# A change to a kernel

A Trainium2 kernel in raw Bass. Each change is traced through the code before it is run; then its result is given, and at the end why.

## The kernel

This version passes the check below. Parts that the changes do not touch are left out, as marked.

~~~python
from contextlib import ExitStack
import concourse.bass as bass
from concourse import mybir
ALU = mybir.AluOpType
ACT = mybir.ActivationFunctionType
AXX = mybir.AxisListType.X
F32 = mybir.dt.float32
# ... lines 8 to 13 stand in the diff
DT = 64
HID = 1024
KT = D // P
HH = H // KT
NP = H // 2
DE = DH + 1
NT = 2
TC = NT * P
NCH = NB * S // TC
CB = TC // S
NI = NT * KT
NJ = HID // P
# ... lines 26 to 29 left out
CHAIN = 3 + 3 * NEWTON
ROOT_SEED = 0x5F3759DF
WCOL = {w: 512 * n for n, w in enumerate(["k0", "q0", "v0", "o0", "k1", "q1", "v1", "o1"])}
WCOL["gate"], WCOL["hid"], WCOL["out"] = 4096, 4096 + 2 * HID, 4096 + 4 * HID
WBLK = 512
NWB = (4096 + 6 * HID) // WBLK
# ... lines 36 to 45 stand in the diff
        eng.wait_ge(s, count)
def build(nc, a, out):
    ctx = ExitStack()
    with ctx:
        def sb(name, shape, dt=F32):
            return ctx.enter_context(nc.sbuf_tensor(name, shape, dt))
        def sem(name):
            return ctx.enter_context(nc.semaphore(name))
        ps = ctx.enter_context(nc.psum_tensor("ps", [P, 8, 512], F32))
        mod_dram = nc.dram_tensor("mod_rows_dram", [NB, 2 * D], F32, kind="Internal").ap()
        w_stage = sb("w_stage", [P, NSTAGE, WBLK])
        w_hi = sb("w_hi", [P, NWB * WBLK], F32R)
        w_lo = sb("w_lo", [P, NWB * WBLK], F32R)
        ident = sb("ident", [P, P])
        seq_sel = sb("seq_sel", [S, P], F32R)
        mask_u8 = sb("mask_u8", [S, S], U8)
# ... lines 62 to 84 stand in the diff
        probs_T = sb("probs_T", [P, 2, 4 * P])
        inv_sum = sb("inv_sum", [P, H])
        o_row = sb("o_row", [P, NT, D])
# ... lines 88 to 98 stand in the diff
        root = sb("root", [P, 3, NT])
        root_i = sb("root_i", [P, NT], I32)
        root_a = sb("root_a", [P, NT])
        root_b = sb("root_b", [P, NT])
# ... lines 103 to 115 stand in the diff
        ident_ready, v_ones_set = sem("ident_ready"), sem("v_ones_set")
        sel_ready, mask_ready = sem("sel_ready"), sem("mask_ready")
# ... lines 118 to 124 stand in the diff
        scores_ready, max_ready, max_clamped = sem("scores_ready"), sem("max_ready"), sem("max_clamped")
        shifted_ready, probs_ready = sem("shifted_ready"), sem("probs_ready")
        pT_ready, pT_copied = sem("pT_ready"), sem("pT_copied")
        pv_ready, inv_ready, o_ready = sem("pv_ready"), sem("inv_ready"), sem("o_ready")
        oT_ready, o_hi_ready, o_lo_ready = sem("oT_ready"), sem("o_hi_ready"), sem("o_lo_ready")
# ... lines 130 to 136 stand in the diff
        xs_gb_ready = [sem(f"xs_gb_ready{n}") for n in range(2)]
        ff_hi_ready, ff_lo_ready = sem("ff_hi_ready"), sem("ff_lo_ready")
        gu_ready, tanh_ready, gate_ready = sem("gu_ready"), sem("tanh_ready"), sem("gate_ready")
        h_ready, h_hi_ready, h_lo_ready = sem("h_ready"), sem("h_hi_ready"), sem("h_lo_ready")
        acc_ready, res_ready = sem("acc_ready"), sem("res_ready")
        block = ctx.enter_context(nc.Block())
        CONSTS = (
# ... lines 144 to 151 stand in the diff
            return t.rearrange("p k (b s) -> p k b s", s=S)
        def mod_of(which, c):
            return modT[:, which, :, bass.ds(c * CB, CB)].unsqueeze(3).to_broadcast([P, KT, CB, S])
        def w_parts(name, k, c0, n, width=D):
            at = WCOL[name] + k * width + c0
            return w_hi[:, at:at + n], w_lo[:, at:at + n]
        @block.sync
        def _(sp):
            def load_w(n):
                wait(sp, w_hi_done, n - NSTAGE + 1)
# ... lines 162 to 178 stand in the diff
                for b in range(CB):
                    sp.dma_start(mod_tile[S * (b % 2):S * (b % 2) + S, b // 2, :],
                                 mod_dram[bass.ds(c * CB + b, 1)].rearrange("a n -> (a n)")
                                 .partition_broadcast(S)).then_inc(modtile_landed, 16)
# ... lines 183 to 295 stand in the diff
                wait(act, pT_ready, n - 1)
                act.activation(probs[:, i % 2, :], shifted[:, i % 2, :], ACT.Exp, scale=SCALE)\
                    .then_inc(probs_ready, 1)
# ... lines 299 to 303 left out
            def output_hi(c, l):
                act.wait_ge(oT_ready, 2 * c + l + 1)
                wait(act, y_ready, 2 * c + l)
                act.activation(o_hi[:], ps[:, OTB, :], ACT.Copy).then_inc(o_hi_ready, 1)
            def squares(src, n, waits, done):
                for s, count in waits:
                    wait(act, s, count)
                for t in range(NT):
                    ins = act.activation(sq_junk[:, t, :], src(t), ACT.Square,
                                         accum_out=sumsq[:, n, t:t + 1])
                ins.then_inc(done, 1)
# ... lines 315 to 319 left out
            def hidden_hi(f, j):
                act.wait_ge(h_ready, NJ * f + j + 1)
                act.activation(h_hi[:, j % 2, :], h_T[:, j % 2, :], ACT.Copy).then_inc(h_hi_ready, 1)
            def hidden(f, j):
# ... lines 324 to 371 stand in the diff
            dve.tensor_scalar(mask_neg[:], mask_u8[:].unsqueeze(1).to_broadcast([S, HH, S]), -BIG,
                              None, ALU.mult).then_inc(mask_ready, 1)
            dve.wait_ge(ident_ready, 1)
            dve.tensor_copy(seq_sel[:].rearrange("q (a r) -> q a r", a=2),
                            ident[0:S, 0:S].unsqueeze(1).to_broadcast([S, 2, S])).then_inc(sel_ready, 1)
# ... lines 377 to 379 left out
            dve.tensor_tensor(mod_rows[:, 0:D], ps[0:NB, 0, D:2 * D], bc_rows[:, D:2 * D], ALU.add)\
                .then_inc(mod_chain, 1)
            dve.wait_ge(mod_chain, 2)
            dve.scalar_tensor_tensor(out=mod_rows[:, 0:D], in0=mod_rows[:, 0:D], scalar=1.0,
                                     in1=rms_rows[:], op0=ALU.add, op1=ALU.mult).then_inc(mod_chain, 1)
            dve.wait_ge(mod_ready, 2)
            dve.tensor_tensor(modT[:].rearrange("p w k b -> p (w k) b"),
# ... lines 387 to 414 stand in the diff
                dve.wait_ge(max_ready, n + 1)
                if l == 0:
                    dve.tensor_scalar(row_max[:], row_max[:], -BIG / 2, None, ALU.max)\
                        .then_inc(max_clamped, 1)
                    dve.wait_ge(max_clamped, NI * c + i + 1)
# ... lines 420 to 423 left out
            def norm_output(c, l, t):
# ... lines 425 to 434 left out
            def output_lo(c, l):
                dve.wait_ge(o_hi_ready, 2 * c + l + 1)
                dve.tensor_tensor(o_lo[:].rearrange("p t k s -> p (t k s)"), ps[:, OTB, :],
                                  o_hi[:].rearrange("p t k s -> p (t k s)"), ALU.subtract)\
                    .then_inc(o_lo_ready, 1)
# ... lines 440 to 458 left out
            def modulate_y(c):
                inverse_root(c, 0, y_squared, c + 1)
                dve.wait_ge(modtile_landed, 16 * CB * (c + 1))
                wait(dve, x1_ready, c)
                for t in range(NT):
                    ins = dve.scalar_tensor_tensor(out=y_mod[:, t, :], in0=ps[:, YB, D * t:D * t + D],
                                                   scalar=root[:, 0, t:t + 1], in1=mod_tile[:, t, 0:D],
                                                   op0=ALU.mult, op1=ALU.mult)
# ... lines 467 to 473 stand in the diff
            def norm_x(n, c):
                inverse_root(c, 1 + n, x_squared, 2 * c + n + 1)
                wait(dve, xsT_ready[n], c)
                for t in range(NT):
                    ins = dve.tensor_scalar(xs_row[n][:, t, :], (x1, x2)[n][:, t, :],
                                            root[:, 1 + n, t:t + 1], None, ALU.mult)
                ins.then_inc(xs_ready[n], 1)
            def gain_in(n, c):
                dve.wait_ge(xsT_ready[n], c + 1)
                wait(dve, xs_gb_ready[n], c)
                dve.tensor_tensor(by_seq(xs_g[n][:]),
                                  ps[:, XTB[n], :].rearrange("p (k b s) -> p k b s", k=KT, s=S),
                                  mod_of(2 * n, c), ALU.mult).then_inc(xs_g_ready[n], 1)
            def ff_input_lo(f):
                dve.wait_ge(ff_hi_ready, f + 1)
                dve.tensor_tensor(ff_lo[:], xs_gb[1][:], ff_hi[:], ALU.subtract).then_inc(ff_lo_ready, 1)
            def hidden(f, j):
                if f is None:
                    return
                n = NJ * f + j
# ... lines 494 to 566 stand in the diff
                terms = [(x[i], y[j]) for x, y in pairs for i, j in ((0, 0), (0, 1), (1, 0))]
                for n, (x, y) in enumerate(terms):
                    mm = pe.matmul(dst, x, y, start=first and n == 0, stop=last and n == len(terms) - 1,
# ... lines 570 to 591 stand in the diff
                t, m = divmod(i, KT)
# ... lines 593 to 607 stand in the diff
                n = NI * (2 * c + l) + i
                pe.wait_ge(probs_ready, n + 1)
                wait(pe, pT_copied, n)
                for j in range(4):
                    mm = pe.transpose(ps[:, PT, P * j:P * j + P], probs[:, i % 2, P * j:P * j + P], ident[:])
                mm.then_inc(pT_ready, 1)
# ... lines 614 to 628 stand in the diff
                for t in range(NT):
                    for k in range(KT):
                        at = P * (KT * t + k)
                        mm = pe.transpose(ps[:, OTB, at:at + P], o_row[:, t, P * k:P * k + P], ident[:])
                mm.then_inc(oT_ready, 1)
            def output_product(c, l):
# ... lines 635 to 637 left out
                for t in range(NT):
                    mm = split_product(ps[:, YB, D * t:D * t + D],
# ... lines 640 to 643 left out
            def transpose_normed(n, c):
                pe.wait_ge(xs_ready[n], c + 1)
                for k in range(KT):
                    for t in range(NT):
                        at = TC * k + P * t
                        mm = pe.transpose(ps[:, XTB[n], at:at + P], xs_row[n][:, t, P * k:P * k + P], ident[:])
                mm.then_inc(xsT_ready[n], 1)
            def hidden(f, j):
# ... lines 652 to 657 left out
                for n, name in enumerate(("gate", "hid")):
                    mm = split_product(ps[:, GU[j % 2], TC * n:TC * n + TC],
# ... lines 660 to 664 left out
            def hidden_out(f, j):
# ... lines 666 to 670 left out
                for t in range(NT):
                    rows = slice(P * t, P * t + P)
                    mm = split_product(ps[:, ACC, D * t:D * t + D],
                                       [((h_hi[:, j % 2, rows], h_lo[:, j % 2, rows]),
                                         w_parts("out", j, 0, D))],
# ... lines 676 to 725 stand in the diff
    from concourse.bass_utils import run_bass_kernel_spmd
# ... lines 727 to 735 left out
    arrays = {
# ... lines 737 to 741 left out
        "bc": np.asarray(inputs["L0_cond_bc"]),
        "rms": np.asarray(inputs["L0_cond_rms_scale"]),
# ... lines 744 to 750 stand in the diff
    aps = {n: nc.dram_tensor(f"in_{n}", v.shape, mybir.dt.from_np(v.dtype), kind="ExternalInput").ap()
# ... lines 752 to 756 left out
~~~

## The check

Each version is built for the chip and then run in the instruction-level simulator with its race detector on. The run must end, and the outputs must be finite and agree with the reference within bounds. A version can fail by a data race, a semaphore race, a deadlock, NaN or inf, wrong values, a read of memory that it has not written, or a refusal by the build. The simulator fills memory that was never written with NaN and refuses most reads of bytes that still belong to an earlier tile.

## Change 1, to the kernel above

~~~diff
--- before.py
+++ after.py
@@ -8,6 +8,7 @@
 F32R = mybir.dt.float32r
 I32 = mybir.dt.int32
 U8 = mybir.dt.uint8
+BF16 = mybir.dt.bfloat16
 P = 128
 NB, S, D = 32, 64, 256
 H, DH = 16, 16
@@ -36,10 +37,11 @@
 NSTAGE = 3
 GU = (0, 1)
 ACC = 2
-SC, PT = 3, 4
-OB = (5, 6)
-QB, KB, VB = 6, 7, 5
-OTB, YB = 7, 5
+SC = (3, 4)
+PT = 5
+OB = (6, 7)
+KB, QB, VB = 7, 6, 5
+OTB, YB = 5, 7
 XTB = (6, 0)
 def wait(eng, s, count):
     if not (isinstance(count, int) and count <= 0):
@@ -62,23 +64,18 @@
         mask_neg = sb("mask_neg", [S, HH, S], F32R)
         condT = sb("condT", [DT, NB])
         condT_silu = sb("condT_silu", [DT, NB])
-        wcT = sb("wcT", [DT, 2 * D])
-        bc_rows = sb("bc_rows", [NB, 2 * D])
-        rms_rows = sb("rms_rows", [NB, D])
-        mod_rows = sb("mod_rows", [NB, 2 * D])
-        modw = sb("modw", [DT, 4, D])
         modb = sb("modb", [P, 4 * KT])
         modT = sb("modT", [P, 4, KT, NB])
         x_T = sb("x_T", [P, KT, TC])
         x_row = sb("x_row", [P, NT, D])
-        in_hi = sb("in_hi", [P, KT, TC], F32R)
-        in_lo = sb("in_lo", [P, KT, TC], F32R)
+        in_hi = [sb(f"in_hi{l}", [P, KT, TC], F32R) for l in range(2)]
+        in_lo = [sb(f"in_lo{l}", [P, KT, TC], F32R) for l in range(2)]
         ff_hi = sb("ff_hi", [P, KT, TC], F32R)
         ff_lo = sb("ff_lo", [P, KT, TC], F32R)
-        q_T = sb("q_T", [P, KT, TC])
-        k_T = sb("k_T", [P, KT, TC])
-        k_diag = sb("k_diag", [P, KT, HH, TC])
-        v_pairs = sb("v_pairs", [P, NT, 2, NP, 2 * DE])
+        q_T = [sb(f"q_T{l}", [P, KT, TC]) for l in range(2)]
+        k_T = [sb(f"k_T{l}", [P, KT, TC]) for l in range(2)]
+        k_diag = [sb(f"k_diag{l}", [P, KT, HH, TC]) for l in range(2)]
+        v_pairs = [sb(f"v_pairs{l}", [P, NT, 2, NP, 2 * DE]) for l in range(2)]
         row_max = sb("row_max", [P, HH])
         shifted = sb("shifted", [P, 2, HH * S])
         probs = sb("probs", [P, 2, HH * S])
@@ -88,11 +85,10 @@
         o_hi = sb("o_hi", [P, NT, KT, P], F32R)
         o_lo = sb("o_lo", [P, NT, KT, P], F32R)
         mod_tile = sb("mod_tile", [P, NT, 2 * D])
-        x_shift = sb("x_shift", [P, NT, D])
         y_mod = sb("y_mod", [P, NT, D])
         x1 = sb("x1", [P, NT, D])
         x2 = sb("x2", [P, NT, D])
-        sq_junk = sb("sq_junk", [P, NT, D])
+        sq_junk = sb("sq_junk", [P, NT, D], BF16)
         sumsq = sb("sumsq", [P, 3, NT])
         mean_sq = sb("mean_sq", [P, NT])
         root_bits = sb("root_bits", [P, NT], I32)
@@ -103,13 +99,19 @@
         xs_row = [sb(f"xs_row{n}", [P, NT, D]) for n in range(2)]
         xs_g = [sb(f"xs_g{n}", [P, KT, TC]) for n in range(2)]
         xs_gb = [sb(f"xs_gb{n}", [P, KT, TC]) for n in range(2)]
-        gate_t = sb("gate_t", [P, 2, TC])
-        gate_s = sb("gate_s", [P, TC])
-        h_T = sb("h_T", [P, 2, TC])
+        gate_t = w_stage[:, 0, :].rearrange("p (j s) -> p j s", j=2)
+        h_T = w_stage[:, 1, :].rearrange("p (j s) -> p j s", j=2)
+        gate_s = w_stage[:, 2, 0:TC]
         h_hi = sb("h_hi", [P, 2, TC], F32R)
         h_lo = sb("h_lo", [P, 2, TC], F32R)
+        sum_next = sb("sum_next", [P, NT, D])
         res_sum = sb("res_sum", [P, NT, D])
         res = sb("res", [P, NT, D])
+        wcT = x2[0:DT].rearrange("p t f -> p (t f)")
+        bc_rows = sum_next[0:NB].rearrange("p t f -> p (t f)")
+        mod_rows = res_sum[0:NB].rearrange("p t f -> p (t f)")
+        rms_rows = res[0:NB, 0, :]
+        modw = [t[0:DT, k, :] for t in (xs_g[1], xs_gb[1]) for k in range(KT)]
         w_landed = [sem(f"w_landed{n}") for n in range(NSTAGE)]
         w_hi_done, w_lo_done = sem("w_hi_done"), sem("w_lo_done")
         consts_landed, pool_set = sem("consts_landed"), sem("pool_set")
@@ -118,7 +120,8 @@
         silu_ready, mod_ready = sem("silu_ready"), sem("mod_ready")
         mod_chain, modT_done, mod_stored = sem("mod_chain"), sem("modT_done"), sem("mod_stored")
         xT_landed, xrow_landed, modtile_landed = sem("xT_landed"), sem("xrow_landed"), sem("modtile_landed")
-        kdiag_landed, res_stored = sem("kdiag_landed"), sem("res_stored")
+        kdiag_landed = [sem(f"kdiag_landed{l}") for l in range(2)]
+        res_stored = sem("res_stored")
         in_hi_ready, in_lo_ready = sem("in_hi_ready"), sem("in_lo_ready")
         k_ready, q_ready, v_ready = sem("k_ready"), sem("q_ready"), sem("v_ready")
         k_copied, q_copied, v_copied = sem("k_copied"), sem("q_copied"), sem("v_copied")
@@ -130,7 +133,8 @@
         y_ready = sem("y_ready")
         y_squared, x_squared, newton = sem("y_squared"), sem("x_squared"), sem("newton")
         shift_ready, y_mod_ready = sem("shift_ready"), sem("y_mod_ready")
-        x1_ready, x2_ready, res_sum_ready = sem("x1_ready"), sem("x2_ready"), sem("res_sum_ready")
+        x1_ready, x2_ready = sem("x1_ready"), sem("x2_ready")
+        sum_ready, sum_moved = sem("sum_ready"), sem("sum_moved")
         xs_ready = [sem(f"xs_ready{n}") for n in range(2)]
         xsT_ready = [sem(f"xsT_ready{n}") for n in range(2)]
         xs_g_ready = [sem(f"xs_g_ready{n}") for n in range(2)]
@@ -144,8 +148,8 @@
             (condT[:], a["condT"]), (wcT[:], a["wcT"]), (mask_u8[:], a["mask"]),
             (bc_rows[:], a["bc"].partition_broadcast(NB)),
             (rms_rows[:], a["rms"].partition_broadcast(NB)),
-            (modw[:, 0, :], a["g1wT"]), (modw[:, 1, :], a["b1wT"]),
-            (modw[:, 2, :], a["g2wT"]), (modw[:, 3, :], a["b2wT"]),
+            (modw[0], a["g1wT"]), (modw[1], a["b1wT"]),
+            (modw[2], a["g2wT"]), (modw[3], a["b2wT"]),
             (modb[:], a["modb"]),
         )
         def by_seq(t):
@@ -162,17 +166,12 @@
                 wait(sp, w_lo_done, n - NSTAGE + 1)
                 sp.dma_start(w_stage[:, n % NSTAGE, :], a["weights"][:, n * WBLK:(n + 1) * WBLK])\
                     .then_inc(w_landed[n % NSTAGE], 16)
-            for n in range(NSTAGE):
-                load_w(n)
-            for dst, src in CONSTS:
-                sp.dma_start(dst, src).then_inc(consts_landed, 16)
-            for n in range(NSTAGE, NWB):
-                load_w(n)
-            def loads(c):
+            def tokens(c):
                 wait(sp, in_lo_ready, 2 * c - 1)
                 sp.dma_start(x_T[:], a["xT"][bass.ds(c, 1)].rearrange("a p k s -> (a p) k s"))\
                     .then_inc(xT_landed, 16)
-                wait(sp, shift_ready, c)
+            def rows(c):
+                wait(sp, x1_ready, c)
                 sp.dma_start(x_row[:], a["x"][bass.ds(c, 1)].rearrange("a t p f -> (a p) t f"))\
                     .then_inc(xrow_landed, 16)
                 wait(sp, y_mod_ready, c)
@@ -183,113 +182,138 @@
             def keys(c, l):
                 sp.wait_ge(k_copied, 2 * c + l + 1)
                 for h in range(HH):
-                    rows = slice(DH * h, DH * h + DH)
-                    sp.dma_start(k_diag[rows, :, h, :], k_T[rows, :, :]).then_inc(kdiag_landed, 16)
-            def store(f):
-                sp.wait_ge(res_ready, f + 1)
-                sp.dma_start(out[bass.ds(f, 1)].rearrange("a t p f -> (a p) t f"), res[:])\
-                    .then_inc(res_stored, 16)
-            def turn(c):
-                loads(c)
-                keys(c, 0)
-                keys(c, 1)
+                    own = slice(DH * h, DH * h + DH)
+                    sp.dma_start(k_diag[l][own, :, h, :], k_T[l][own, :, :]).then_inc(kdiag_landed[l], 16)
+            def turn(c0, c1):
+                if c0 is not None:
+                    tokens(c0)
+                if c1 is not None:
+                    keys(c1, 1)
+                if c0 is not None:
+                    keys(c0, 0)
+                    rows(c0)
+            tokens(0)
+            for n in range(NSTAGE):
+                load_w(n)
+            for dst, src in CONSTS:
+                sp.dma_start(dst, src).then_inc(consts_landed, 16)
+            for n in range(NSTAGE, 8):
+                load_w(n)
+            keys(0, 0)
+            for n in range(8, 12):
+                load_w(n)
             sp.wait_ge(mod_stored, 16)
-            turn(0)
-            with sp.Fori(1, NCH) as c:
-                turn(c)
-                store(c - 1)
-            store(NCH - 1)
-            sp.wait_ge(res_stored, 16 * NCH)
+            rows(0)
+            for n in range(12, NWB):
+                load_w(n)
+            turn(1, 0)
+            turn(2, 1)
+            with sp.Fori(3, NCH) as c:
+                turn(c, c - 1)
+            turn(None, NCH - 1)
         @block.gpsimd
         def _(pool):
             pool.memset(ident[:], 0.0).then_inc(pool_set, 1)
-            pool.memset(k_diag[:], 0.0).then_inc(pool_set, 1)
-            pool.memset(v_pairs[:], 0.0).then_inc(pool_set, 1)
-            pool.wait_ge(pool_set, 3)
+            for l in range(2):
+                pool.memset(k_diag[l][:], 0.0).then_inc(pool_set, 1)
+                pool.memset(v_pairs[l][:], 0.0).then_inc(pool_set, 1)
+            pool.wait_ge(pool_set, 5)
             pool.affine_select(out=ident[:], in_=ident[:], compare_op=ALU.not_equal, fill=1.0,
                                base=0, pattern=[[-1, P]], channel_multiplier=1).then_inc(ident_ready, 1)
             pool.wait_ge(ident_ready, 1)
-            pool.memset(v_pairs[0:S, :, :, :, DH:DE], 1.0).then_inc(v_ones_set, 1)
-            pool.wait_ge(v_ones_set, 1)
-            pool.memset(v_pairs[S:P, :, :, :, DE + DH:2 * DE], 1.0).then_inc(v_ones_set, 1)
-            pool.wait_ge(v_ones_set, 2)
+            for l in range(2):
+                pool.memset(v_pairs[l][0:S, :, :, :, DH:DE], 1.0).then_inc(v_ones_set, 1)
+                pool.wait_ge(v_ones_set, 2 * l + 1)
+                pool.memset(v_pairs[l][S:P, :, :, :, DE + DH:2 * DE], 1.0).then_inc(v_ones_set, 1)
+                pool.wait_ge(v_ones_set, 2 * l + 2)
             pool.wait_ge(mod_chain, 3)
             pool.dma_start(mod_dram, mod_rows[:]).then_inc(mod_stored, 16)
             def shift_in(c):
                 pool.wait_ge(xrow_landed, 16 * (c + 1))
                 pool.wait_ge(modtile_landed, 16 * CB * (c + 1))
-                wait(pool, x1_ready, c)
-                pool.tensor_tensor(x_shift[:], x_row[:], mod_tile[:, :, D:2 * D], ALU.add)\
+                pool.tensor_tensor(x_row[:], x_row[:], mod_tile[:, :, D:2 * D], ALU.add)\
                     .then_inc(shift_ready, 1)
             def new_x1(c):
                 pool.wait_ge(y_mod_ready, c + 1)
                 pool.wait_ge(shift_ready, c + 1)
-                wait(pool, res_sum_ready, c)
+                wait(pool, sum_ready, c)
                 wait(pool, xs_ready[0], c)
-                pool.tensor_tensor(x1[:], y_mod[:], x_shift[:], ALU.add).then_inc(x1_ready, 1)
+                pool.tensor_tensor(x1[:], y_mod[:], x_row[:], ALU.add).then_inc(x1_ready, 1)
             def bias_in(n, c):
                 pool.wait_ge(xs_g_ready[n], c + 1)
-                wait(pool, in_hi_ready if n == 0 else ff_hi_ready, 2 * c if n == 0 else c)
+                wait(pool, (in_lo_ready, ff_lo_ready)[n], (2 * c, c)[n])
                 pool.tensor_tensor(by_seq(xs_gb[n][:]), by_seq(xs_g[n][:]), mod_of(2 * n + 1, c),
                                    ALU.add).then_inc(xs_gb_ready[n], 1)
             def sum_residuals(c):
                 pool.wait_ge(x2_ready, c + 1)
-                wait(pool, res_ready, c)
-                pool.tensor_tensor(res_sum[:], x1[:], x2[:], ALU.add).then_inc(res_sum_ready, 1)
+                wait(pool, sum_moved, c)
+                pool.tensor_tensor(sum_next[:], x1[:], x2[:], ALU.add).then_inc(sum_ready, 1)
+            def store(f):
+                pool.wait_ge(res_ready, f + 1)
+                pool.dma_start(out[bass.ds(f, 1)].rearrange("a t p f -> (a p) t f"), res[:])\
+                    .then_inc(res_stored, 16)
             def hidden_lo(f, j):
                 pool.wait_ge(h_hi_ready, NJ * f + j + 1)
                 pool.tensor_tensor(h_lo[:, j % 2, :], h_T[:, j % 2, :], h_hi[:, j % 2, :],
                                    ALU.subtract).then_inc(h_lo_ready, 1)
-            def turn(c, f):
+            def hidden(f, *js):
+                for j in js:
+                    if f is not None:
+                        hidden_lo(f, j)
+            def turn(c0, c1, f):
                 if f is not None:
                     bias_in(1, f)
-                if c is not None:
-                    shift_in(c)
-                for j in range(4):
-                    if f is not None:
-                        hidden_lo(f, j)
-                if c is not None:
-                    new_x1(c)
-                for j in range(4, 7):
-                    if f is not None:
-                        hidden_lo(f, j)
-                if c is not None:
-                    bias_in(0, c)
+                if c0 is not None:
+                    shift_in(c0)
+                hidden(f, 0)
+                if c1 is not None:
+                    sum_residuals(c1)
+                hidden(f, 1, 2)
+                if c0 is not None:
+                    hidden(f, 3)
+                    new_x1(c0)
+                    hidden(f, 4, 5)
+                    bias_in(0, c0)
+                    hidden(f, 6, 7)
+                else:
+                    hidden(f, 3, 4, 5, 6, 7)
                 if f is not None:
-                    hidden_lo(f, 7)
-                if c is not None:
-                    sum_residuals(c)
+                    store(f)
             pool.wait_ge(modT_done, 1)
-            turn(0, None)
-            with pool.Fori(1, NCH) as c:
-                turn(c, c - 1)
-            turn(None, NCH - 1)
+            turn(0, None, None)
+            turn(1, 0, None)
+            turn(2, 1, 0)
+            with pool.Fori(3, NCH) as c:
+                turn(c, c - 1, c - 2)
+            turn(None, NCH - 1, NCH - 2)
+            turn(None, None, NCH - 1)
+            pool.wait_ge(res_stored, 16 * NCH)
         @block.scalar
         def _(act):
             act.wait_ge(consts_landed, 16 * len(CONSTS))
             act.activation(condT_silu[:], condT[:], ACT.Silu).then_inc(silu_ready, 1)
-            for n in range(NWB):
-                act.wait_ge(w_landed[n % NSTAGE], 16 * (n // NSTAGE + 1))
-                act.activation(w_hi[:, n * WBLK:(n + 1) * WBLK], w_stage[:, n % NSTAGE, :], ACT.Copy)\
-                    .then_inc(w_hi_done, 1)
+            def weights_hi(*ns):
+                for n in ns:
+                    act.wait_ge(w_landed[n % NSTAGE], 16 * (n // NSTAGE + 1))
+                    act.activation(w_hi[:, n * WBLK:(n + 1) * WBLK], w_stage[:, n % NSTAGE, :], ACT.Copy)\
+                        .then_inc(w_hi_done, 1)
             def input_hi(c, l):
                 if l == 0:
                     act.wait_ge(xT_landed, 16 * (c + 1))
-                    wait(act, v_ready, 2 * c)
-                    wait(act, in_lo_ready, 2 * c)
+                    wait(act, v_ready, 2 * c - 1)
                 else:
                     act.wait_ge(xs_gb_ready[0], c + 1)
-                act.activation(in_hi[:], (x_T if l == 0 else xs_gb[0])[:], ACT.Copy)\
+                act.activation(in_hi[l][:], (x_T if l == 0 else xs_gb[0])[:], ACT.Copy)\
                     .then_inc(in_hi_ready, 1)
             def ff_input_hi(f):
                 act.wait_ge(xs_gb_ready[1], f + 1)
                 act.activation(ff_hi[:], xs_gb[1][:], ACT.Copy).then_inc(ff_hi_ready, 1)
             def copy_kq(c, l):
                 act.wait_ge(k_ready, 2 * c + l + 1)
-                wait(act, kdiag_landed, 16 * HH * (2 * c + l))
-                act.activation(k_T[:], ps[:, KB, :], ACT.Copy).then_inc(k_copied, 1)
+                wait(act, kdiag_landed[l], 16 * HH * c)
+                act.activation(k_T[l][:], ps[:, KB, :], ACT.Copy).then_inc(k_copied, 1)
                 act.wait_ge(q_ready, 2 * c + l + 1)
-                act.activation(q_T[:], ps[:, QB, :], ACT.Copy).then_inc(q_copied, 1)
+                act.activation(q_T[l][:], ps[:, QB, :], ACT.Copy).then_inc(q_copied, 1)
             def exponentials(c, l, i):
                 n = NI * (2 * c + l) + i
                 act.wait_ge(shifted_ready, n + 1)
@@ -324,48 +348,66 @@
                 if f is not None:
                     tanh(f, j)
                     hidden_hi(f, j)
-            def attention(c, l, f):
-                j = 7 * l
+            def attention(c, l):
                 exponentials(c, l, 0)
-                hidden(f, j)
+                exponentials(c, l, 1)
                 copy_pT(c, l, 0)
-                exponentials(c, l, 1)
+                exponentials(c, l, 2)
                 copy_pT(c, l, 1)
-                exponentials(c, l, 2)
+                exponentials(c, l, 3)
                 copy_pT(c, l, 2)
-                exponentials(c, l, 3)
-                if l == 0:
-                    hidden(f, 1)
                 copy_pT(c, l, 3)
-                if l == 0:
-                    hidden(f, 2)
-                output_hi(c, l)
-            def turn(c, f):
-                if c is not None:
-                    input_hi(c, 0)
-                    copy_kq(c, 0)
+            def turn(c0, c1, f):
+                if c0 is not None:
+                    input_hi(c0, 0)
+                if c1 is not None:
+                    copy_kq(c1, 1)
                 if f is not None:
                     ff_input_hi(f)
-                if c is None:
-                    for j in range(NJ):
-                        hidden(f, j)
-                    return
-                attention(c, 0, f)
+                if c0 is not None:
+                    copy_kq(c0, 0)
+                if c1 is not None:
+                    attention(c1, 1)
+                hidden(f, 0)
+                if c1 is not None:
+                    output_hi(c1, 1)
+                if c0 is not None:
+                    attention(c0, 0)
+                if c1 is not None:
+                    squares(lambda t: x2[:, t, :], 2, [(x2_ready, c1 + 1), (x_squared, 2 * c1 + 1)], x_squared)
+                hidden(f, 1)
+                if c0 is not None:
+                    output_hi(c0, 0)
+                hidden(f, 2)
+                if c0 is not None:
+                    squares(lambda t: ps[:, YB, D * t:D * t + D], 0,
+                            [(y_ready, 2 * c0 + 1), (x_squared, 2 * c0)], y_squared)
                 hidden(f, 3)
-                squares(lambda t: ps[:, YB, D * t:D * t + D], 0,
-                        [(y_ready, 2 * c + 1), (x_squared, 2 * c)], y_squared)
-                hidden(f, 4)
-                hidden(f, 5)
-                squares(lambda t: x1[:, t, :], 1, [(x1_ready, c + 1), (y_squared, c + 1)], x_squared)
-                hidden(f, 6)
-                input_hi(c, 1)
-                copy_kq(c, 1)
-                attention(c, 1, f)
-                squares(lambda t: x2[:, t, :], 2, [(x2_ready, c + 1), (x_squared, 2 * c + 1)], x_squared)
-            turn(0, None)
-            with act.Fori(1, NCH) as c:
-                turn(c, c - 1)
-            turn(None, NCH - 1)
+                if c0 is not None:
+                    squares(lambda t: x1[:, t, :], 1, [(x1_ready, c0 + 1), (y_squared, c0 + 1)], x_squared)
+                for j in range(4, NJ):
+                    hidden(f, j)
+                    if j == 5 and c0 is not None:
+                        input_hi(c0, 1)
+            weights_hi(0, 1, 2)
+            input_hi(0, 0)
+            weights_hi(3, 4, 5, 6, 7)
+            copy_kq(0, 0)
+            weights_hi(8, 9, 10, 11)
+            attention(0, 0)
+            output_hi(0, 0)
+            weights_hi(12, 13)
+            squares(lambda t: ps[:, YB, D * t:D * t + D], 0, [(y_ready, 1)], y_squared)
+            weights_hi(14, 15)
+            squares(lambda t: x1[:, t, :], 1, [(x1_ready, 1), (y_squared, 1)], x_squared)
+            input_hi(0, 1)
+            weights_hi(16, 17, 18, 19)
+            turn(1, 0, None)
+            turn(2, 1, 0)
+            with act.Fori(3, NCH) as c:
+                turn(c, c - 1, c - 2)
+            turn(None, NCH - 1, NCH - 2)
+            turn(None, None, NCH - 1)
         @block.vector
         def _(dve):
             dve.wait_ge(consts_landed, 16 * len(CONSTS))
@@ -387,28 +429,27 @@
                               ps[:, 1, 0:4 * KT * NB].rearrange("p (i b) -> p i b", b=NB),
                               modb[:].unsqueeze(2).to_broadcast([P, 4 * KT, NB]), ALU.add)\
                 .then_inc(modT_done, 1)
-            for n in range(NWB):
-                dve.wait_ge(w_hi_done, n + 1)
-                dve.tensor_tensor(w_lo[:, n * WBLK:(n + 1) * WBLK], w_stage[:, n % NSTAGE, :],
-                                  w_hi[:, n * WBLK:(n + 1) * WBLK], ALU.subtract).then_inc(w_lo_done, 1)
-            dve.wait_ge(modT_done, 1)
-            dve.wait_ge(v_ones_set, 2)
+            def weights_lo(*ns):
+                for n in ns:
+                    dve.wait_ge(w_hi_done, n + 1)
+                    dve.tensor_tensor(w_lo[:, n * WBLK:(n + 1) * WBLK], w_stage[:, n % NSTAGE, :],
+                                      w_hi[:, n * WBLK:(n + 1) * WBLK], ALU.subtract).then_inc(w_lo_done, 1)
             def input_lo(c, l):
                 dve.wait_ge(in_hi_ready, 2 * c + l + 1)
-                dve.tensor_tensor(in_lo[:], (x_T if l == 0 else xs_gb[0])[:], in_hi[:], ALU.subtract)\
+                dve.tensor_tensor(in_lo[l][:], (x_T if l == 0 else xs_gb[0])[:], in_hi[l][:], ALU.subtract)\
                     .then_inc(in_lo_ready, 1)
             def values(c, l):
                 dve.wait_ge(v_ready, 2 * c + l + 1)
                 for par in range(2):
                     for b in range(2):
                         ins = dve.tensor_copy(
-                            v_pairs[S * par:S * par + S, :, b, :, DE * par:DE * par + DH],
+                            v_pairs[l][S * par:S * par + S, :, b, :, DE * par:DE * par + DH],
                             ps[S * b:S * b + S, VB, :].rearrange("p (t j e d) -> p t j e d",
                                                                   t=NT, j=NP, e=2)[:, :, :, par, :])
                 ins.then_inc(v_copied, 1)
             def shift_scores(c, l, i):
                 n = NI * (2 * c + l) + i
-                scores = ps[:, SC, :].rearrange("p (h s) -> p h s", s=S)
+                scores = ps[:, SC[i % 2], :].rearrange("p (h s) -> p h s", s=S)
                 dve.wait_ge(scores_ready, n + 1)
                 wait(dve, shifted_ready, n)
                 dve.tensor_reduce(row_max[:], scores, AXX, ALU.max).then_inc(max_ready, 1)
@@ -467,7 +508,7 @@
                 ins.then_inc(y_mod_ready, 1)
             def new_x2(c):
                 dve.wait_ge(y_ready, 2 * c + 2)
-                wait(dve, res_sum_ready, c)
+                wait(dve, sum_ready, c)
                 wait(dve, xs_ready[1], c)
                 dve.tensor_tensor(x2[:].rearrange("p t f -> p (t f)"), ps[:, YB, :],
                                   x1[:].rearrange("p t f -> p (t f)"), ALU.add).then_inc(x2_ready, 1)
@@ -494,73 +535,103 @@
                 g, u = ps[:, GU[j % 2], 0:TC], ps[:, GU[j % 2], TC:2 * TC]
                 dve.wait_ge(tanh_ready, n + 1)
                 wait(dve, h_ready, n)
-                dve.scalar_tensor_tensor(out=gate_s[:], in0=gate_t[:, j % 2, :], scalar=1.0, in1=g,
+                dve.scalar_tensor_tensor(out=gate_s, in0=gate_t[:, j % 2, :], scalar=1.0, in1=g,
                                          op0=ALU.add, op1=ALU.mult).then_inc(gate_ready, 1)
                 dve.wait_ge(gate_ready, n + 1)
                 wait(dve, h_lo_ready, NJ * f + max(j - 1, 0))
-                dve.scalar_tensor_tensor(out=h_T[:, j % 2, :], in0=gate_s[:], scalar=0.5, in1=u,
+                dve.scalar_tensor_tensor(out=h_T[:, j % 2, :], in0=gate_s, scalar=0.5, in1=u,
                                          op0=ALU.mult, op1=ALU.mult).then_inc(h_ready, 1)
+            def move_sum(f):
+                if f is None:
+                    return
+                dve.wait_ge(sum_ready, f + 1)
+                wait(dve, res_ready, f)
+                dve.tensor_copy(res_sum[:], sum_next[:]).then_inc(sum_moved, 1)
             def result(f):
                 if f is None:
                     return
                 dve.wait_ge(acc_ready, f + 1)
-                dve.wait_ge(res_sum_ready, f + 1)
+                dve.wait_ge(sum_moved, f + 1)
                 wait(dve, res_stored, 16 * f)
                 dve.tensor_tensor(res[:].rearrange("p t f -> p (t f)"), ps[:, ACC, :],
                                   res_sum[:].rearrange("p t f -> p (t f)"), ALU.add).then_inc(res_ready, 1)
-            def attention(c, l, f):
-                shift_scores(c, l, 0)
-                hidden(f, 7 * l)
-                shift_scores(c, l, 1)
-                shift_scores(c, l, 2)
-                shift_scores(c, l, 3)
-                norm_output(c, l, 0)
-                if l == 0:
-                    hidden(f, 1)
-                norm_output(c, l, 1)
-                if l == 0:
-                    hidden(f, 2)
-                else:
-                    result(f)
-                output_lo(c, l)
-            def turn(c, f):
-                if c is not None:
-                    input_lo(c, 0)
+            def attention(c, l):
+                for i in range(NI):
+                    shift_scores(c, l, i)
+                for t in range(NT):
+                    norm_output(c, l, t)
+            def turn(c0, c1, f):
+                if c0 is not None:
+                    input_lo(c0, 0)
+                move_sum(f)
+                if c1 is not None:
+                    values(c1, 1)
                 if f is not None:
                     gain_in(1, f)
-                if c is not None:
-                    values(c, 0)
-                if f is not None:
                     ff_input_lo(f)
-                if c is None:
-                    for j in range(NJ):
-                        hidden(f, j)
-                    result(f)
-                    return
-                attention(c, 0, f)
+                if c0 is not None:
+                    values(c0, 0)
+                if c1 is not None:
+                    attention(c1, 1)
+                hidden(f, 0)
+                if c1 is not None:
+                    output_lo(c1, 1)
+                if c0 is not None:
+                    shift_scores(c0, 0, 0)
+                    shift_scores(c0, 0, 1)
+                if c1 is not None:
+                    new_x2(c1)
+                if c0 is not None:
+                    shift_scores(c0, 0, 2)
+                    shift_scores(c0, 0, 3)
+                    norm_output(c0, 0, 0)
+                    norm_output(c0, 0, 1)
+                if c1 is not None:
+                    norm_x(1, c1)
+                hidden(f, 1)
+                if c0 is not None:
+                    output_lo(c0, 0)
+                hidden(f, 2)
+                if c0 is not None:
+                    modulate_y(c0)
                 hidden(f, 3)
-                modulate_y(c)
                 hidden(f, 4)
+                if c0 is not None:
+                    norm_x(0, c0)
                 hidden(f, 5)
-                norm_x(0, c)
+                if c0 is not None:
+                    gain_in(0, c0)
+                    input_lo(c0, 1)
                 hidden(f, 6)
-                gain_in(0, c)
-                input_lo(c, 1)
-                values(c, 1)
-                attention(c, 1, f)
-                new_x2(c)
-                norm_x(1, c)
-            turn(0, None)
-            with dve.Fori(1, NCH) as c:
-                turn(c, c - 1)
-            turn(None, NCH - 1)
+                hidden(f, 7)
+                result(f)
+            weights_lo(0, 1, 2)
+            input_lo(0, 0)
+            weights_lo(3, 4, 5, 6, 7)
+            values(0, 0)
+            weights_lo(8, 9, 10, 11)
+            attention(0, 0)
+            output_lo(0, 0)
+            weights_lo(12, 13)
+            modulate_y(0)
+            weights_lo(14, 15)
+            norm_x(0, 0)
+            gain_in(0, 0)
+            input_lo(0, 1)
+            weights_lo(16, 17, 18, 19)
+            turn(1, 0, None)
+            turn(2, 1, 0)
+            with dve.Fori(3, NCH) as c:
+                turn(c, c - 1, c - 2)
+            turn(None, NCH - 1, NCH - 2)
+            turn(None, None, NCH - 1)
         @block.tensor
         def _(pe):
             pe.wait_ge(consts_landed, 16 * len(CONSTS))
             pe.wait_ge(silu_ready, 1)
             pe.matmul(ps[0:NB, 0, :], condT_silu[:], wcT[:], start=True, stop=True).then_inc(mod_ready, 1)
             for i in range(4 * KT):
-                mm = pe.matmul(ps[:, 1, NB * i:NB * i + NB], modw[:, i // KT, P * (i % KT):P * (i % KT) + P],
+                mm = pe.matmul(ps[:, 1, NB * i:NB * i + NB], modw[i // KT][:, P * (i % KT):P * (i % KT) + P],
                                condT[:], start=True, stop=True)
             mm.then_inc(mod_ready, 1)
             def split_product(dst, pairs, first=True, last=True):
@@ -570,22 +641,25 @@
                                    skip_group_check=True)
                 return mm
             def project(c, l):
+                g = 2 * c + l
                 w = "k0 q0 v0".split() if l == 0 else "k1 q1 v1".split()
                 pe.wait_ge(w_lo_done, WCOL[w[2]] // WBLK + 1)
-                pe.wait_ge(in_lo_ready, 2 * c + l + 1)
-                xs = [(in_hi[:, k, :], in_lo[:, k, :]) for k in range(KT)]
-                for name, b, done in ((w[0], KB, k_ready), (w[1], QB, q_ready)):
+                pe.wait_ge(in_lo_ready, g + 1)
+                xs = [(in_hi[l][:, k, :], in_lo[l][:, k, :]) for k in range(KT)]
+                for name, b, copied, done in ((w[0], KB, k_copied, k_ready), (w[1], QB, q_copied, q_ready)):
+                    wait(pe, copied, g)
+                    if name == "k1":
+                        pe.wait_ge(y_mod_ready, c + 1)
                     for m in range(KT):
                         mm = split_product(ps[:, b, TC * m:TC * m + TC],
                                            [(w_parts(name, k, P * m, P), xs[k]) for k in range(KT)],
                                            first=m == 0)
                     mm.then_inc(done, 1)
-                if l == 0:
-                    wait(pe, x2_ready, c)
+                wait(pe, v_copied, g)
                 for t in range(NT):
                     rows = slice(P * t, P * t + P)
                     mm = split_product(ps[:, VB, D * t:D * t + D],
-                                       [((in_hi[:, k, rows], in_lo[:, k, rows]), w_parts(w[2], k, 0, D))
+                                       [((in_hi[l][:, k, rows], in_lo[l][:, k, rows]), w_parts(w[2], k, 0, D))
                                         for k in range(KT)], first=t == 0)
                 mm.then_inc(v_ready, 1)
             def scores(c, l, i):
@@ -593,15 +667,16 @@
                 n = NI * (2 * c + l) + i
                 if i == 0:
                     pe.wait_ge(q_copied, 2 * c + l + 1)
-                    pe.wait_ge(kdiag_landed, 16 * HH * (2 * c + l + 1))
-                wait(pe, shifted_ready, n)
+                    pe.wait_ge(kdiag_landed[l], 16 * HH * (c + 1))
+                wait(pe, shifted_ready, n - 1)
+                out_bank = SC[i % 2]
                 if l == 0:
-                    pe.matmul(ps[:, SC, :], seq_sel[:], mask_neg[:].rearrange("q h s -> q (h s)"),
+                    pe.matmul(ps[:, out_bank, :], seq_sel[:], mask_neg[:].rearrange("q h s -> q (h s)"),
                               start=True, stop=False, skip_group_check=True)
                 for b in range(2):
                     at = S * (2 * t + b)
-                    mm = pe.matmul(ps[S * b:S * b + S, SC, :], q_T[:, m, at:at + S],
-                                   k_diag[:, m, :, at:at + S], start=l == 1, stop=True,
+                    mm = pe.matmul(ps[S * b:S * b + S, out_bank, :], q_T[l][:, m, at:at + S],
+                                   k_diag[l][:, m, :, at:at + S], start=l == 1, stop=True,
                                    skip_group_check=True)
                 mm.then_inc(scores_ready, 1)
             def transpose_probs(c, l, i):
@@ -614,15 +689,15 @@
             def weigh_values(c, l, i):
                 t, m = divmod(i, KT)
                 n = NI * (2 * c + l) + i
-                if i == 0:
-                    pe.wait_ge(v_copied, 2 * c + l + 1)
                 pe.wait_ge(pT_copied, n + 1)
+                if l == 0 and i == KT:
+                    wait(pe, x2_ready, c)
                 for j in range(4):
                     pair = 4 * m + j
                     for b in range(2):
                         mm = pe.matmul(ps[S * b:S * b + S, OB[t], 2 * DE * pair:2 * DE * (pair + 1)],
                                        probs_T[:, i % 2, P * j + S * b:P * j + S * b + S],
-                                       v_pairs[:, t, b, pair, :], start=True, stop=True)
+                                       v_pairs[l][:, t, b, pair, :], start=True, stop=True)
                 mm.then_inc(pv_ready, 1)
             def transpose_output(c, l):
                 pe.wait_ge(o_ready, NT * (2 * c + l + 1))
@@ -676,50 +751,66 @@
                                        first=j == 0 and t == 0, last=j == NJ - 1)
                 if j == NJ - 1:
                     mm.then_inc(acc_ready, 1)
-            def attention(c, l, f):
-                scores(c, l, 0)
-                hidden(f, 7 * l)
-                for i in range(1, NI):
-                    scores(c, l, i)
-                    transpose_probs(c, l, i - 1)
-                    weigh_values(c, l, i - 1)
-                if l == 0:
-                    hidden(f, 1)
-                transpose_probs(c, l, NI - 1)
-                weigh_values(c, l, NI - 1)
-                if l == 0:
-                    hidden(f, 2)
-                else:
-                    hidden_out(f, NJ - 1)
-                transpose_output(c, l)
-                if l == 0:
-                    hidden(f, 3)
-                output_product(c, l)
-            def turn(c, f):
-                if c is not None:
-                    project(c, 0)
+            def attention_rest(c, l, projected):
+                pe.wait_ge(q_copied, projected)
+                pe.wait_ge(k_copied, projected)
+                pe.wait_ge(v_copied, projected)
+                transpose_probs(c, l, 0)
+                scores(c, l, 2)
+                weigh_values(c, l, 0)
+                transpose_probs(c, l, 1)
+                scores(c, l, 3)
+                weigh_values(c, l, 1)
+                transpose_probs(c, l, 2)
+                weigh_values(c, l, 2)
+                transpose_probs(c, l, 3)
+                weigh_values(c, l, 3)
+            def turn(c0, c1, f):
+                if c1 is not None:
+                    project(c1, 1)
                 if f is not None:
                     transpose_normed(1, f)
-                if c is None:
-                    for j in range(NJ):
-                        hidden(f, j)
-                    hidden_out(f, NJ - 1)
-                    return
-                attention(c, 0, f)
+                if c0 is not None:
+                    project(c0, 0)
+                if c1 is not None:
+                    scores(c1, 1, 0)
+                    scores(c1, 1, 1)
+                    attention_rest(c1, 1, 2 * c1 + (2 if c0 is None else 3))
+                hidden(f, 0)
+                if c1 is not None:
+                    transpose_output(c1, 1)
+                if c0 is not None:
+                    scores(c0, 0, 0)
+                    scores(c0, 0, 1)
+                if c1 is not None:
+                    output_product(c1, 1)
+                if c0 is not None:
+                    attention_rest(c0, 0, 2 * c0 + 1)
+                hidden(f, 1)
+                if c0 is not None:
+                    transpose_output(c0, 0)
+                hidden(f, 2)
+                if c0 is not None:
+                    output_product(c0, 0)
+                hidden(f, 3)
                 hidden(f, 4)
                 hidden(f, 5)
+                if c0 is not None:
+                    transpose_normed(0, c0)
                 hidden(f, 6)
-                transpose_normed(0, c)
-                project(c, 1)
-                attention(c, 1, f)
-            pe.wait_ge(modT_done, 1)
-            pe.wait_ge(mod_chain, 3)
+                hidden(f, 7)
+                hidden_out(f, NJ - 1)
             pe.wait_ge(mask_ready, 1)
             pe.wait_ge(sel_ready, 1)
-            turn(0, None)
-            with pe.Fori(1, NCH) as c:
-                turn(c, c - 1)
-            turn(None, NCH - 1)
+            pe.wait_ge(mod_chain, 3)
+            pe.wait_ge(modT_done, 1)
+            turn(0, None, None)
+            turn(1, 0, None)
+            turn(2, 1, 0)
+            with pe.Fori(3, NCH) as c:
+                turn(c, c - 1, c - 2)
+            turn(None, NCH - 1, NCH - 2)
+            turn(None, None, NCH - 1)
 def kernel(**inputs):
     import numpy as np
     import concourse.bacc as bacc
@@ -744,7 +835,7 @@
         "g1wT": T("L1_cond_g1w"), "b1wT": T("L1_cond_b1w"),
         "g2wT": T("L1_cond_g2w"), "b2wT": T("L1_cond_b2w"),
         "modb": np.concatenate([cols("L1_cond_" + n) for n in ("g1b", "b1b", "g2b", "b2b")], axis=1),
-        "mask": np.asarray(inputs["mask_SxS_bk1"]).view(np.uint8),
+        "mask": np.asarray(inputs["mask_SxS_bk1"]),
     }
     arrays = {n: np.ascontiguousarray(v) for n, v in arrays.items()}
     nc = bacc.Bacc("TRN2", target_bir_lowering=False, num_devices=1)
~~~

### Trace

1. The hunks, in order.
- BF16 is added. PSUM banks move: SC=(3,4), PT=5, OB=(6,7), OTB=5, YB=7; KB/QB/VB stay 7/6/5.
- `in_hi`, `in_lo`, `q_T`, `k_T`, `k_diag`, `v_pairs` become one per layer; `x_shift` goes; `sq_junk` is bf16.
- `gate_t`, `h_T`, `gate_s` alias `w_stage`; `wcT`, `bc_rows`, `mod_rows`, `rms_rows`, `modw` alias `x2`, `sum_next`, `res_sum`, `res`, `xs_g[1]`/`xs_gb[1]`.
- `kdiag_landed` becomes a pair; `sum_ready`, `sum_moved` replace `res_sum_ready`.
- SP: tokens/rows/keys, with weight loads interleaved. Pool: two-layer memsets, in-place `shift_in`, and the stores.
- ACT, DVE, PE: three-stage pipeline `turn(c0, c1, f)` with a prologue. DVE loses `dve.wait_ge(modT_done, 1)` and `dve.wait_ge(v_ones_set, 2)`.
- The mask loses `.view(np.uint8)`.

2. Space per partition. Weights plus stage: 81920+6144=88064. ident, seq_sel, masks, cond, modb, modT: 4448. x_T, x_row: 4096. in: 8192; ff: 4096; q/k: 8192; k_diag: 32768; v_pairs: 8704. shifted, probs, probs_T, row_max: 12320. inv_sum, o_row, o_hi/lo: 6208. mod_tile: 4096; y_mod, x1, x2: 6144; sq_junk: 1024; small root buffers: about 200. xs: 12288; h_hi/lo: 4096; sum_next, res_sum, res: 6144. The sum is about 211080, against about 208 KiB usable by the Trainium skill's SBUF page. It fits by under 2 KiB.

3. Aliases. Is `wcT` in `x2` overwritten early? `new_x2(0)` waits `y_ready` 2, from PE matmuls behind the one that reads `wcT`. `mod_rows` in `res_sum`: `move_sum(0)` follows DVE's `modtile_landed` wait, and SP issued that load after `sp.wait_ge(mod_stored, 16)`. `modw`: `gain_in(1,0)` waits on a later PE transpose. `gate_t` in `w_stage` slot 0: tanh follows `gu_ready`, PE's FF input needs `ff_lo_ready`, and DVE produces that after `weights_lo(16, 17, 18, 19)`. All are ordered.

4. Banks in turn(1,0). `project(0,1)` writes k into 7, where y(0,0) sat: `pe.wait_ge(y_mod_ready, c + 1)` covers it, and DVE's modulate waited `y_squared`. q into 6 replaces XTB[0], covered by `in_lo_ready`. `project(1,0)` waits k/q/v_copied 2. `attention_rest(0,1,3)` waits all three copies at 3 before PT=5 and OB=6,7 are written. `output_product(0,1)` puts y in 7; `weigh_values(1,0,2)` waits `x2_ready` 1. Scores alternate 3 and 4 with `shifted_ready` n-1, so the previous user of the same bank, n-2, has been read. Bank 5 as OTB starts after `pT_copied`, which `weigh_values` waits on. These close, apart from `output_product`'s own waits, which are left out.

5. Deadlock in the prologue? load_w(7) needs `w_lo_done` 5; DVE reaches it in `weights_lo(3..7)`. `keys(0,0)` needs `k_copied` 1; ACT gives it after weights_hi(7). load_w(11) needs 9, met after `values(0,0)`. rows(0) then lets modulate_y(0) go; Pool gives x1, ACT the squares, Pool `bias_in`, ACT `input_hi(0,1)`. No cycle.

6. Deadlock in turn(3,2,1)? `move_sum(1)` needs `sum_ready` 2, from Pool's previous turn. Pool's `sum_residuals(2)` needs `x2_ready` 3; PE reaches `output_product(2,1)` after hidden(1,0) only. Pool's `new_x1(3)` follows hidden_lo 3, and DVE modulates before hidden 3. `bias_in(0,3)` follows hidden_lo 5; PE transposes between hidden 5 and 6, and ACT converts after hidden 5. No cycle on the printed lines. The last turns, (None,7,6) and (None,None,7), skip c0 work consistently on all engines.

7. Reuse by layer. `in_hi[0]` for c=1 waits `v_ready` 1; `k_T[l]` waits `kdiag_landed[l]` at 128·c; `k_diag[l]` is rewritten after `k_copied`, behind a PE projection issued after the old scores. `x_row` waits `x1_ready` c. All ordered. `sq_junk` in bf16 leaves the `accum_out` destination `sumsq` F32, and ScalarE sums its fp32 results, so the values hold.

8. The removed waits. `modT_done` is kept on PE and Pool. What replaced `v_ones_set` 2? Pool writes `v_pairs[l]` zeros, waits `pool_set` 5, selects ident with `ident_ready`, then writes the ones: `pool.memset(v_pairs[l][0:S, :, :, :, DH:DE], 1.0)` and the `S:P` half. No printed instruction on another engine waits on `v_ones_set`; only Pool does.

9. Are the zeros ordered before `values(0,0)`? DVE has `dve.wait_ge(ident_ready, 1)`, after Pool's `pool_set` wait: yes. The ones columns are disjoint from the columns `values` writes, so DVE does not collide with them.

10. Who orders the ones before the first reader? PE's `weigh_values(0,0,0)` reads `v_pairs[l][:, t, b, pair, :]`, all 34 columns, ones included. Before it PE waits consts_landed, silu_ready, mask_ready, sel_ready, mod_chain 3, modT_done, w_lo_done 3, in_lo_ready 1, the copies at 1, kdiag_landed[0] 128, probs_ready, shifted_ready 1, pT_copied. Those come from DVE, ACT and SP. DVE's only Pool wait up to there is `ident_ready`, raised before the ones. ACT takes nothing printed from Pool before `squares` of x1. SP issues `keys(0, 0)` before `sp.wait_ge(mod_stored, 16)`; `mod_stored` is the first later Pool signal any engine takes. PE's own old `v_copied` wait, now in `attention_rest`, reached the ones only through the deleted DVE wait.

11. Could a left-out line supply it? Lines 377-379 have just room for the first modulation row. `copy_pT` and `norm_output` bodies are unseen, but the version before had its `v_ones_set` wait in the deleted line. Layer 1's `v_pairs[1]` is ordered later through `mod_stored`, rows(0) and x1. Layer 0 is not: Pool's memsets and PE's first product are unordered. In time Pool likely finishes long before, so values would be right, yet nothing orders the two accesses.

12. Mask: without the view, the array keeps its own dtype; if that is bool, `from_np` and a non-casting SP DMA into U8 matter. The input's dtype is not printed, so this remains a smaller risk of refusal.

13. Ranking: the unordered ones memset against the PE read of `v_pairs[0]` holds on every schedule as a missing edge; the mask dtype is only possible. The forecast is that the race detector reports `v_pairs0` first.

Verdict before the run: it fails with a data race (chance of passing: 14 in 100).

### Result

The version failed with a data race.

~~~text
RaceCondition: Single-core race (core 0)
READ(v_pairs0) without proper synchronization with prior op WRITE(v_pairs0) which is Pool instruction #12, but this READ is only synchronized with Pool instructions through #11.
Prior Instruction I-281 :  PL Memset wait:S[ident_ready]>=1 out=[dt.float32@v_pairs0_set+16:[[1088, 64], [34, 32]]] mode=Const constant=1065353216  update:S[v_ones_set]++1
Current Instruction I-2385 :  PE Matmult wait:S[pT_copied]>=1 out=[dt.float32@ps_set+3072:[[4096, 64], [1, 34]]] in=[dt.float32@v_pairs0_set:[[1088, 128], [1, 34]], dt.float32@probs_T_set:[[1024, 128], [1, 64]]] start_tensor_calc=True stop_tensor_calc=True tile_size=(128, 64) tile_position=(0, 0) 
~~~

## Trying a fix

Steps 8 and 10 found this fault. Prior instruction I-281, Pool #12, is the first ones memset of `v_pairs0`, raising `v_ones_set`; I-2385 is the PE product waiting on `pT_copied`, synchronized through Pool #11 only. Restoring DVE's wait, at 4, before `values(0, 0)` orders both layers' ones through `v_copied`.

~~~diff
--- before.py
+++ after.py
@@ -609,4 +609,5 @@
             input_lo(0, 0)
             weights_lo(3, 4, 5, 6, 7)
+            dve.wait_ge(v_ones_set, 4)
             values(0, 0)
             weights_lo(8, 9, 10, 11)
~~~

All four ones memsets now precede the first `v_copied` increment, and PE takes that count before `weigh_values(0, 0, 0)`. Pool reaches `v_ones_set` 4 before its `mod_chain` wait, needing nothing from DVE, so no cycle arises. The count 4 is the total, so no later increment can race. No space is added. What remains is a second fault hidden by the early stop, mainly in waits on left-out lines; the printed bank and alias orders appear closed. Chance of passing: 86 in 100.

The patched version passed the check.

The patched version passed the check, so the run confirms that the added wait closes the missing edge; it was not run on a chip. The patch cures the fault and gives up no part of the change. It holds DVE for layer 1's ones as well, which `mod_stored` already orders before their use; a count of 2 would cover layer 0. `pe.wait_ge(v_ones_set, 4)` beside `pe.wait_ge(mask_ready, 1)` would be another place.

## Why change 1 failed

The deciding rule is on the Trainium skill's architecture page: engines run in parallel and synchronise only through semaphores. Before the change two chains protected these lines: the deleted DVE wait followed by `v_copied`, and SP's wait on `mod_stored` ahead of its first token and key loads. Change 1 broke the second by moving `tokens(0)` and `keys(0, 0)` forward. A chip would have the same hole: a late Pool would leave zeros in the sum column.

The trace in hindsight. Step 10 decided it, listing PE's waits up to the first product and finding none that covers the ones; step 8 found the deleted wait. One sentence of step 10 is false: the old `v_copied` wait did not reach the ones only through the deleted DVE wait, since `mod_stored`, SP's first loads and `xT_landed` ordered them as well, until the change moved those loads forward. The conclusion for the new version stands. The space total of step 2 recounts to 211080.

Step 11 rested on left-out lines for `copy_pT` and `norm_output`, and step 4 on those of `output_product`; the message confirms that nothing hidden supplied the edge. Step 11's remark that Pool likely finishes long before is a guess: the message shows the memset ahead of the read in the simulated run, but not by how much. The mask dtype doubt of step 12 is settled for this check: the failing version was built and ran, and the patched version, which differs from it by one DVE wait, keeps that mask line and passed.

To carry over. When a wait is deleted, or code is moved ahead of one, find every engine that inherited an ordering through that wait, and check that the setup's last write, not an earlier signal from the same engine, still reaches the first reader.
